# A change to a kernel

A Trainium2 kernel in raw Bass. Each change is traced through the code before it is run; then its result is given, and at the end why.

## The inputs

From the reference program:

~~~python
kernel_name = 'mk_flamingo_gated_d2_seqx_r8_3cdee5'
~~~

The reference program's inputs, by name, type and shape:

~~~text
x: float32 [8, 128, 128]
ctx_1024: float32 [8, 128, 128]
g_xattn: float32 [2]
g_ffn: float32 [2]
L0_xattn_w: float32 [1, 1, 128]
L0_xattn_u: float32 [1, 1, 128]
L0_ffn_Wr: float32 [128, 8]
L0_ffn_W1: float32 [8, 128, 512]
L0_ffn_b1: float32 [8, 512]
L0_ffn_W2: float32 [8, 512, 128]
L0_ffn_b2: float32 [8, 128]
L0_ffn_fw1: float32 [128, 512]
L0_ffn_fb1: float32 [512]
L0_ffn_fw2: float32 [512, 128]
L0_ffn_fb2: float32 [128]
L1_xattn_Wq: float32 [128, 128]
L1_xattn_bq: float32 [128]
L1_xattn_Wk: float32 [128, 128]
L1_xattn_bk: float32 [128]
L1_xattn_Wv: float32 [128, 128]
L1_xattn_bv: float32 [128]
L1_xattn_ln_g: float32 [128]
L1_xattn_ln_b: float32 [128]
L1_xattn_Wo: float32 [128, 128]
L1_xattn_bo: float32 [128]
L1_ffn_W1: float32 [512, 128]
L1_ffn_b1: float32 [512]
L1_ffn_W2: float32 [128, 512]
L1_ffn_b2: float32 [128]
L1_ffn_scale: float32 []
~~~

## The kernel

This version passes the check below. Parts that the changes do not touch are left out, as marked.

~~~python
from contextlib import ExitStack
import concourse.bass as bass
# ... lines 3 to 9 stand in the diff
FB = FF // P
NE = 8
FALL = NE
NF = NE + 1
CAP = max(int(1.25 * (4 * 256 * 2 / NE)), 4)
NH = 16
DH = D // NH
NL = 4
EPS = 1e-5
# ... lines 19 to 31 stand in the diff
C_L1B1 = C_B1 + NF * FB
NCOL = C_L1B1 + FB
S_KV, S_Q, S_O, S_R = 0, 2 * D, 3 * D, 4 * D
NSMALL = 4 * D + NE
# ... lines 36 to 86 stand in the diff
def flamingo_kernel(nc, ctxT, x_in, cols, gates, rows, small, w_up, w_down, b2, l1_up, l1_down, out):
    with ExitStack() as ctx:
        def sb(name, shape, dt=F32):
            return ctx.enter_context(nc.sbuf_tensor(name, shape, dt))
        def bank(name):
            return ctx.enter_context(nc.psum_tensor(name, [P, 512], F32))
        def sem(name):
            return ctx.enter_context(nc.semaphore(name))
        ctxT_sb = sb("ctxT_sb", [P, NB * P])
        x = sb("x", [P, NB, D])
        xn = sb("xn", [P, NB, D])
# ... lines 98 to 106 stand in the diff
        w1d = sb("w1d", [P, FB, D])
        ew = sb("ew", [P, 2])
        decay = sb("decay", [P, SCAN])
# ... lines 110 to 112 left out
        diag_u = sb("diag_u", [P, P])
# ... lines 114 to 132 stand in the diff
        top = sb("top", [P, NB, 8])
# ... lines 134 to 145 left out
        before = sb("before", [P, NE, NB + 1], BF16)
        coef = sb("coef", [P, NB, NF])
        coefT = sb("coefT", [NF, NB, P])
        q_sb = sb("q_sb", [P, 2, D])
        xT3 = sb("xT3", [P, 2, P])
        oT = sb("oT", [P, 2, P])
        xT5 = sb("xT5", [P, 2, P])
        en = sb("en", [P, 2, NH, NH])
        mx = sb("mx", [P, 2, NH])
        pr = sb("pr", [P, 2, NH, NH])
        sm = sb("sm", [P, 2, NH])
# ... lines 157 to 164 stand in the diff
        u_mask = decay[0:NL, 0:2 * NL * P].rearrange("p (i j t) -> p i j t", i=2, j=NL)
        hid1 = ctxT_sb[:, :].rearrange("p (i r t) -> p i r t", i=2, r=FB)
        work = [bank(f"ps_work{i}") for i in range(NWORK)]
        ps_num = bank("ps_num")
        ps_den = bank("ps_den")
        ps_turn = bank("ps_turn")
        ps_logit = bank("ps_logit")
        ps_rank = bank("ps_rank")
# ... lines 173 to 179 stand in the diff
        def place(n):
            return work_bank("down", n // CHUNK)[:, n % CHUNK * D:(n % CHUNK + 1) * D]
# ... lines 182 to 184 left out
        ld_ctx, ld_x, ld_col, ld_gate, ld_row, ld_small, ld_b2, ld_l1 = (
            sem(f"ld_{n}") for n in ("ctx", "x", "col", "gate", "row", "small", "b2", "l1"))
# ... lines 187 to 192 stand in the diff
        bn_ok, aggr_ok, ve_ok, rstd_ok, norm_ok = ([sem(f"{n}{i}") for i in range(5)] for n in (
            "bn_ok", "aggr_ok", "ve_ok", "rstd_ok", "norm_ok"))
        er_ok, mix_ps, dn_ok, rec_ok, mixed_ok, x1_ok = (
            sem(n) for n in ("er_ok", "mix_ps", "dn_ok", "rec_ok", "mixed_ok", "x1_ok"))
        turn_ps, xnT_ok, logit_ps, logit_ok = (sem(n) for n in ("turn_ps", "xnT_ok", "logit_ps", "logit_ok"))
        ch, egap_ok = sem("choose_step"), sem("egap_ok")
        rk, elig_ok, rank_ps = sem("rank_step"), sem("elig_ok"), sem("rank_ps")
        coef_ok, coefT_ps, coefT_ok = (
            sem(n) for n in ("coef_ok", "coefT_ps", "coefT_ok"))
        up_ps, up_ok, down_ps, sum_ok = (sem(n) for n in ("up_ps", "up_ok", "down_ps", "sum_ok"))
        T3_ps, T3_ok, q_ps, q_ok = (sem(n) for n in ("T3_ps", "T3_ok", "q_ps", "q_ok"))
        eprod_ok, ered_ok, max_ok, sub_ok, exp_ok, vprod_ok, soft_ok, rs_ok, vred_ok, att_ok = (
            sem(n) for n in ("eprod_ok", "ered_ok", "max_ok", "sub_ok", "exp_ok", "vprod_ok", "soft_ok", "rs_ok",
                             "vred_ok", "att_ok"))
        T4_ps, oT_ok, wo_ps, x3_ok, T5_ps, T5_ok = (
# ... lines 208 to 213 stand in the diff
            sp.dma_start(ctxT_sb[:, :], ctxT).then_inc(ld_ctx, 16)
# ... lines 215 to 227 stand in the diff
                sp.wait_ge(y_ok, t + 1)
                sp.dma_start(out[t, :, :], x[:, t, :]).then_inc(stored, 16)
            sp.wait_ge(stored, 16 * NB)
# ... lines 231 to 283 stand in the diff
            nc.scalar.activation(ew[:, :], col[:, C_W:C_U + 1], ACT.Exp).then_inc(ew_ok, 1)
            act.wait_ge(ld_ctx, 16)
            for g in range(NG):
# ... lines 287 to 298 stand in the diff
                        nc.scalar.copy(v_sb[:, t, :], work_bank("kv", t)[:, D:2 * D]).then_inc(kv_ok, 1)
# ... lines 300 to 318 stand in the diff
                    if t >= 2:
                        act.wait_ge(q_ps, t - 1)
                    nc.scalar.copy(xT3[:, t % 2, :], T3).then_inc(T3_ok, 1)
                elif name == "query":
                    t, = a
# ... lines 324 to 335 stand in the diff
                elif name == "turn5":
# ... lines 337 to 341 left out
                elif name == "up1":
# ... lines 343 to 349 left out
                    last.then_inc(hid1_ok, 1)
                elif name == "low2":
                    t, = a
# ... lines 353 to 360 stand in the diff
                if ready is not None:
                    dve.wait_ge(ready, count)
                for t in tiles:
                    last = nc.vector.bn_stats(bn[:, t, :], source(t))
                last.then_inc(bn_ok[i], 1)
                call = tiles[0] // len(tiles) + 1
                dve.wait_ge(bn_ok[i], call)
                for t in tiles:
                    last = nc.vector.bn_aggr(mv[:, i, t, :], bn[:, t, :])
                last.then_inc(aggr_ok[i], 1)
                dve.wait_ge(aggr_ok[i], call)
                a, b = tiles[0], tiles[-1] + 1
                nc.vector.tensor_scalar(ve[:, i, a:b], mv[:, i, a:b, 1], EPS, None, ALU.add).then_inc(ve_ok[i], 1)
            def norm(i, tiles, source, target):
                dve.wait_ge(rstd_ok[i], tiles[0] // len(tiles) + 1)
                for t in tiles:
                    last = nc.vector.tensor_scalar(target(t), source(t), mv[:, i, t, 0:1], rstd[:, i, t:t + 1],
                                                   ALU.subtract, ALU.mult)
                last.then_inc(norm_ok[i], 1)
            def x_tile(t):
# ... lines 381 to 397 stand in the diff
                nc.vector.tensor_tensor(seg(src, 0, g, 1), seg(src, 1, g, 1),
                                        ctxT_sb[:, :].rearrange("p (b s) -> p b s", s=P)[:, g * GT:(g + 1) * GT, :],
                                        ALU.mult).then_inc(ekv_ok, 1)
                a, b = g * GT * SEG, (g + 1) * GT * SEG
                back = slice(b, a, -1)
                for s in (1, 0):
                    if s == 0:
                        dve.wait_ge(ekv_ok, g + 1)
                    nc.vector.tensor_tensor_scan(fwd[:, s, a:b], decay[:, a:b], src[:, s, a:b], 0.0,
                                                 ALU.mult, ALU.add)
                    last = nc.vector.tensor_tensor_scan(bwd[:, s, back], decay[:, back], src[:, s, back], 0.0,
                                                        ALU.mult, ALU.add)
# ... lines 410 to 448 stand in the diff
                    last.then_inc(ch, 1)
# ... lines 450 to 458 left out
                    for i in range(2):
                        last = nc.vector.tensor_tensor(
                            hot[:, i, :, :], iota_e[:, :].unsqueeze(1).broadcast_to([P, NB, NE]),
                            topf[:, :, i:i + 1].broadcast_to([P, NB, NE]), ALU.is_equal)
                    last.then_inc(ch, 1)
# ... lines 464 to 469 stand in the diff
                    nc.vector.reciprocal(wt[:, 0, :], den2[:, :]).then_inc(ch, 1)
# ... lines 471 to 498 left out
                elif name == "coef":
# ... lines 500 to 504 left out
                    nc.vector.tensor_scalar(coef[:, :, FALL], over[:, :], tg[:, G_F0:G_F0 + 1], None,
                                            ALU.mult).then_inc(coef_ok, 1)
# ... lines 507 to 513 stand in the diff
                    dve.wait_ge(coef_ok, 1)
                    for n in range(c * CHUNK, (c + 1) * CHUNK):
# ... lines 516 to 521 left out
                elif name == "stat3":
                    t, = a
# ... lines 524 to 532 stand in the diff
                    nc.vector.tensor_reduce(e2.rearrange("p h g -> p (h g)"),
                                            eprod[t % 2].rearrange("p (e d) -> p e d", d=DH), AX_X,
# ... lines 535 to 540 left out
                elif name == "soft":
# ... lines 542 to 545 left out
                    nc.vector.reciprocal(rs[:, t % 2, :], sm[:, t % 2, :]).then_inc(rs_ok, 1)
# ... lines 547 to 552 stand in the diff
                    dve.wait_ge(rs_ok, t + 1)
# ... lines 554 to 566 left out
                elif name == "wo":
                    t, = a
# ... lines 569 to 575 stand in the diff
                    t, = a
                    if t == 0:
# ... lines 578 to 597 stand in the diff
                    nc.vector.scalar_tensor_tensor(x[:, t, :], Y5, tg[:, G_F1:G_F1 + 1], x[:, t, :],
                                                   ALU.mult, ALU.add).then_inc(y_ok, 1)
        @block.tensor
        def _(pe):
            mm = nc.tensor.matmul
            def bank_free(*item):
                n = WORK.index(item) - NWORK
                if n < 0:
                    return
                kind, *b = WORK[n]
# ... lines 608 to 626 stand in the diff
                elif name == "mix":
# ... lines 628 to 640 left out
                elif name == "rows":
                    g, = a
                    pe.wait_ge(norm_ok[1], g + 1)
                    if g:
                        pe.wait_ge(xnT_ok, g)
# ... lines 646 to 655 stand in the diff
                    d = ps_rank[:, e * NB:(e + 1) * NB]
# ... lines 657 to 659 left out
                elif name == "coef":
                    pe.wait_ge(coef_ok, 1)
                    for g in range(NG):
                        pe.wait_ge(coefT_ok, g) if g else pe.wait_ge(xnT_ok, NG)
                        for i in range(GT):
                            last = nc.tensor.transpose(ps_turn[0:NF, i * P:(i + 1) * P], coef[:, g * GT + i, :],
# ... lines 666 to 679 stand in the diff
                    for n in range(c * CHUNK, (c + 1) * CHUNK):
                        t, e = TERMS[n]
                        if e is None:
                            pe.wait_ge(ld_b2, 16)
                            pe.wait_ge(coefT_ok, NG)
# ... lines 685 to 693 stand in the diff
                    t, = a
# ... lines 695 to 712 left out
                elif name == "turn5":
                    t, = a
                    pe.wait_ge(norm_ok[4], t + 1)
                    if t:
                        pe.wait_ge(fac_ok, t)
                    nc.tensor.transpose(T5, xn[:, t, :], ident[:, :]).then_inc(T5_ps, 1)
# ... lines 719 to 727 stand in the diff
                    pe.wait_ge(fac_ok, t + 1)
# ... lines 729 to 731 left out
                    for j in range(FB):
                        d = ps_h1[:, j * P:(j + 1) * P]
                        mm(d, w1u[:, j * P:(j + 1) * P], xT5[:, t % 2, :], start=True, stop=False)
                        last = mm(d, even1[:, t % 2, :], u_mask[:, t % 2, j, :], start=False, stop=True)
                    last.then_inc(up1_ps, 1)
# ... lines 737 to 744 stand in the diff
                    if t:
# ... lines 746 to 755 stand in the diff
    from concourse.bass_utils import run_bass_kernel_spmd
# ... lines 757 to 759 left out
    w_up = np.concatenate([a["L0_ffn_W1"], a["L0_ffn_fw1"][None]]).transpose(1, 0, 2)
    w_down = np.concatenate([a["L0_ffn_W2"], a["L0_ffn_fw2"][None]]).reshape(NF, FB, P, D).transpose(2, 0, 1, 3)
    by_dim = a["L1_xattn_Wv"].reshape(NH, DH, D).transpose(1, 0, 2).reshape(D, D)
    arrays = {
# ... lines 764 to 769 left out
# ... lines 770 to 776 stand in the diff
        "w_down": w_down,
# ... lines 778 to 789 left out
~~~

## The check

Each version is built for the chip and then run in the instruction-level simulator with its race detector on. The run must end, and the outputs must be finite and agree with the reference within bounds. A version can fail by a data race, a semaphore race, a deadlock, NaN or inf, wrong values, a read of memory that it has not written, or a refusal by the build. The simulator fills memory that was never written with NaN and refuses most reads of bytes that still belong to an earlier tile.

## Change 1, to the kernel above

~~~diff
--- before.py
+++ after.py
@@ -3,7 +3,7 @@
 from concourse import mybir
 P = 128
 NB = 8
-GT = 4
+GT = 2
 NG = NB // GT
 D = 128
 FF = 512
@@ -19,13 +19,17 @@
 SEG = P + 1
 SCAN = NB * SEG + 1
 NTERM = NF + 1
-CHUNK = 4
+CHUNK = 2
+PAIRS = FB // 2
+HG = 5
+S_X, S_WT = 16.0, 256.0
 NWORK = 3
 INV_SQRT_D = float(D) ** -0.5
 ALU = mybir.AluOpType
 ACT = mybir.ActivationFunctionType
 F32 = mybir.dt.float32
 BF16 = mybir.dt.bfloat16
+F16 = mybir.dt.float16
 U32 = mybir.dt.uint32
 AX_X = mybir.AxisListType.X
 C_W, C_U, C_LNG, C_LNB, C_B1 = 0, 1, 2, 3, 4
@@ -36,51 +40,56 @@
 R_KV, R_Q, R_O, R_B2 = 0, 2 * D, 3 * D, 4 * D
 NROW = 5 * D
 G_X0, G_F0, G_X1, G_F1, G_SCALE = range(5)
-PIECES = ["stat3", "norm3", "turn3", "query", "eprod", "esum", "vprod", "soft", "vsum", "norm4", "turn4",
-          "wo", "norm5", "turn5", "lora", "up1", "low2", "down1"]
-LAG = [0, 2, 3, 4, 5, 10, 13, 14, 18, 21, 22, 23, 25, 26, 27, 29, 32, 34]
+PIECES = {"stat3": 0.5, "norm3": 2, "turn3": 2.5, "query": 3.5, "eprod": 4.5, "esum": 7, "vprod": 11, "soft": 13,
+          "vsum": 14, "norm4": 18, "turn4": 18.5, "wo": 20, "stat5": 21, "norm5": 23, "turn5": 23.5, "lora": 25,
+          "up1": 27, "low2": 30, "down1": 32}
+T_UP, T_DOWN = 0.64, 1.7
+FFNS = (FALL, *range(NE))
 def timeline():
     items = []
     at = 0.0
     def put(when, *item):
         items.append((when, len(items), item))
-    for g, n in ((0, -12), (1, -7)):
-        put(n, "mix", g)
-    put(-8, "kv", 1)
-    put(-13, "kv", 0)
-    put(-6, "rows", 0)
-    blocks = [("up", 0, e, j) for e in (FALL, *range(NE)) for j in range(FB)]
-    for i, b in enumerate(blocks):
-        if i == 8:
-            put(at, "rows", 1)
-        if i == 10:
-            put(at, "choose")
-        if i >= 13 and (i - 13) % 2 == 0 and (i - 13) // 2 < NE:
-            put(at, "rank", (i - 13) // 2)
-        if i == 31:
-            put(at, "coef")
-        put(at, *b)
-        at += 1
-    def down(t):
+    def up(g, ffns):
         nonlocal at
-        for n in range(t * NTERM, (t + 1) * NTERM):
-            at += 1
-            if (n + 1) % CHUNK == 0:
-                put(at, "down", n // CHUNK)
-        done = at + -((t + 1) * NTERM) % CHUNK
-        for piece, lag in zip(PIECES, LAG):
-            put(done + lag + 0.5, piece, t)
-    for t in range(GT):
-        down(t)
-    for e in (FALL, *range(NE)):
-        for j in range(FB):
-            put(at, "up", 1, e, j)
-            at += 1
-    for t in range(GT, NB):
-        down(t)
-    return [item for _, _, item in sorted(items, key=lambda x: x[:2])]
-NTH_UP = {(g, e): g * NF + i for g in range(NG) for i, e in enumerate((FALL, *range(NE)))}
-TERMS = [(t, e) for t in range(NB) for e in (None, FALL, *range(NE))]
+        for e in ffns:
+            for i in range(PAIRS):
+                put(at, "up", g, e, i)
+                at += T_UP
+    def down(c):
+        nonlocal at
+        put(at, "down", c)
+        at += T_DOWN
+        t, last = divmod(c + 1, NTERM // CHUNK)
+        if last == 0:
+            for piece, lag in PIECES.items():
+                put(at + lag, piece, t - 1)
+    head = [("split", FALL), ("scan", 0), ("kv", 0), ("scan", 1), ("mix", 0), ("stat1", 0), ("split", 0), ("scan", 2),
+            ("rows", 0), ("mix", 1), ("split", 1), ("stat1", 1)]
+    for i, item in enumerate(head):
+        put(i - 20, *item)
+    for when, *item in ((0.5, "scan", 3), (1, "rows", 1), (3, "mix", 2), (4, "stat1", 2), (6, "rows", 2),
+                        (8, "mix", 3), (9, "stat1", 3), (11, "rows", 3), (2, "kv", 1), (7, "kv", 2), (12, "kv", 3),
+                        *((2 + 1.5 * i, "split", 2 + i) for i in range(NE - 2)),
+                        (13, "choose"), (15, "choose2"), *((16.5 + 1.3 * e, "rank", e) for e in range(NE)), (27, "coef")):
+        put(when, *item)
+    up(0, FFNS)
+    up(1, FFNS)
+    at = max(at, 28.0)
+    per_tile = NTERM // CHUNK
+    for g in range(NG):
+        for c in range(per_tile):
+            down(2 * g * per_tile + c)
+        for c in range(per_tile):
+            down((2 * g + 1) * per_tile + c)
+            if g + 2 < NG:
+                up(g + 2, [e for _, e in TERMS[c * CHUNK:(c + 1) * CHUNK] if e is not None])
+    order = [item for _, _, item in sorted(items, key=lambda x: x[:2])]
+    for g in range(NG):
+        order.insert(order.index(("rows", g)) + 2, ("logits", g))
+    return order
+NTH_UP = {(g, e): g * NF + i for g in range(NG) for i, e in enumerate(FFNS)}
+TERMS = [(t, e) for t in range(NB) for e in (None, *FFNS)]
 TIMELINE = timeline()
 WORK = [("kv", t) if item[0] == "kv" else item for item in TIMELINE if item[0] in ("kv", "up", "down")
         for t in (range(item[1] * GT, item[1] * GT + GT) if item[0] == "kv" else (0,))]
@@ -98,9 +107,13 @@
         col = sb("col", [P, NCOL])
         gate = sb("gate", [P, 5])
         tg = sb("tg", [P, 4])
-        row = sb("row", [1, NROW])
+        row5 = sb("row5", [NROW // D, D])
+        row_part = sb("row_part", [NROW // D, 3, D], BF16)
+        row3 = sb("row3", [3, NROW], BF16)
         sw = sb("sw", [P, NSMALL])
-        wu = sb("wu", [P, NF, FF])
+        w_stage = sb("w_stage", [P, 3, FF])
+        wu = sb("wu", [P, 2, NF, FF], F16)
+        wr = sb("wr", [P, 2, NE], F16)
         wd = sb("wd", [P, NF, FB, D])
         b2_sb = sb("b2_sb", [NF, D])
         w1u = sb("w1u", [P, FF])
@@ -114,19 +127,21 @@
         ident = sb("ident", [P, P])
         tri = sb("tri", [P, P], BF16)
         ones_bf = sb("ones_bf", [P, P], BF16)
-        ones_row = sb("ones_row", [1, P])
+        ones3 = sb("ones3", [3, P], BF16)
         iota_e = sb("iota_e", [P, NE])
         minus_half = sb("minus_half", [P, NB])
         one8 = sb("one8", [P, NB])
         mask_s = sb("mask_s", [NL, NL, P])
+        mask16 = sb("mask16", [FB * NL, NL, P // NL])
+        pick = sb("pick", [P, FB, FB * NL])
         on = sb("on", [P, NB, D])
-        mixed = sb("mixed", [P, GT * D])
+        mixed = sb("mixed", [P, 2, GT * D])
         bn = sb("bn", [P, NB, 6])
         mv = sb("mv", [P, 5, NB, 2])
         ve = sb("ve", [P, 5, NB])
         rstd = sb("rstd", [P, 5, NB])
-        xnT = sb("xnT", [P, NB, P])
-        hid = sb("hid", [P, NF, FB, GT * P])
+        xnT = sb("xnT", [P, 2, NB, P], F16)
+        hid = sb("hid", [P, 2, NF, FB, GT * P])
         k_sb = sb("k_sb", [P, NB, D])
         v_sb = sb("v_sb", [P, NB, D])
         logit = sb("logit", [P, NB, NE])
@@ -157,8 +172,9 @@
         rs = sb("rs", [P, 2, NH])
         att = sb("att", [P, 2, D])
         even1 = sb("even1", [NL, 2, P])
-        even2 = sb("even2", [NL, 2, FB, NL, P // NL])
-        low = sb("low", [NL, 2, FB, P])
+        even2 = sb("even2", [FB * NL, 2, NL, P // NL])
+        odd2 = sb("odd2", [P, 2, FB * (FB * NL + NL)])
+        low = sb("low", [FB * NL, 2, P])
         eprod = [fwd[:, :, :].rearrange("p a s -> p (a s)")[:, 0:NH * NH * DH],
                  bwd[:, :, :].rearrange("p a s -> p (a s)")[:, 0:NH * NH * DH]]
         vprod = src[:, :, :].rearrange("p a s -> p (a s)")[:, 0:NH * NH * DH]
@@ -173,7 +189,8 @@
         ps_q, ps_o, ps_x5, ps_h1, ps_y = ps_num, ps_den, ps_turn, ps_logit, ps_rank
         T3, Q = ps_q[:, 0:P], ps_q[:, P:2 * P]
         T4, WO = ps_o[:, 0:P], ps_o[:, P:2 * P]
-        T5, FAC = ps_x5[:, 0:P], ps_x5[0:NL, P:4 * P]
+        T5, EVEN1, U1, EVEN2 = ps_x5[:, 0:P], ps_x5[0:NL, P:2 * P], ps_x5[0:NL, 2 * P:3 * P], \
+            ps_x5[0:FB * NL, 3 * P:3 * P + P // NL]
         Y5 = ps_y[:, 0:D]
         def work_bank(*item):
             return work[WORK.index(item) % NWORK]
@@ -187,6 +204,9 @@
         ld_up = [sem(f"ld_up{e}") for e in range(NF)]
         ld_dn = [sem(f"ld_dn{e}") for e in range(NF)]
         consts, zeroed, masks, mask_ok = sem("consts"), sem("zeroed"), sem("masks"), sem("mask_ok")
+        row_step, row3_ok, scaled, high_ok, split_ok, xhigh_ok, odd2_ok = (
+            sem(n) for n in ("row_step", "row3_ok", "scaled", "high_ok", "split_ok", "xhigh_ok", "odd2_ok"))
+        wr_step, eprod2_ok, vprod2_ok = sem("wr_step"), sem("eprod2_ok"), sem("vprod2_ok")
         ew_ok, tg_ok, ek_ok, decay_ok, diag_ok = (sem(n) for n in ("ew_ok", "tg_ok", "ek_ok", "decay_ok", "diag_ok"))
         ekv_ok, scan_ok = sem("ekv_ok"), sem("scan_ok")
         kv_ps, kv_ok = sem("kv_ps"), sem("kv_ok")
@@ -208,6 +228,25 @@
             sem(n) for n in ("T4_ps", "oT_ok", "wo_ps", "x3_ok", "T5_ps", "T5_ok"))
         fac_ps, fac_ok, up1_ps, hid1_ok, low_ps, low_ok, y_ps, y_ok, stored = (
             sem(n) for n in ("fac_ps", "fac_ok", "up1_ps", "hid1_ok", "low_ps", "low_ok", "y_ps", "y_ok", "stored"))
+        def query_key_products(ops, eng, t, h0, h1, done):
+            eng.wait_ge(q_ok, t + 1)
+            eng.wait_ge(kv_ok, t + 1)
+            if t >= 2:
+                eng.wait_ge(ered_ok, t - 1)
+            shape = [P, h1 - h0, NH, DH]
+            qv = q_sb[:, t % 2, h0 * DH:h1 * DH].rearrange("p (h g d) -> p h g d", h=h1 - h0, g=1).broadcast_to(shape)
+            kv = k_sb[:, t, :].rearrange("p (h g d) -> p h g d", h=1, g=NH).broadcast_to(shape)
+            ops.tensor_tensor(eprod[t % 2].rearrange("p (h g d) -> p h g d", h=NH, g=NH)[:, h0:h1, :, :], qv, kv,
+                              ALU.mult).then_inc(done, 1)
+        def weight_value_products(ops, eng, t, h0, h1, done):
+            eng.wait_ge(exp_ok, t + 1)
+            if t >= 1:
+                eng.wait_ge(vred_ok, t)
+            shape = [P, h1 - h0, DH, NH]
+            pv = pr[:, t % 2, h0:h1, :].unsqueeze(2).broadcast_to(shape)
+            vv = v_sb[:, t, :].rearrange("p (h d g) -> p h d g", h=1, g=NH).broadcast_to(shape)
+            ops.tensor_tensor(vprod.rearrange("p (h d g) -> p h d g", h=NH, d=DH)[:, h0:h1, :, :], pv, vv,
+                              ALU.mult).then_inc(done, 1)
         block = ctx.enter_context(nc.Block())
         @block.sync
         def _(sp):
@@ -215,13 +254,19 @@
             sp.dma_start(col[:, :], cols).then_inc(ld_col, 16)
             sp.dma_start(x[:, :, :].rearrange("p b d -> p (b d)"), x_in).then_inc(ld_x, 16)
             sp.dma_start(sw[:, :], small).then_inc(ld_small, 16)
-            sp.dma_start(row[:, :], rows).then_inc(ld_row, 16)
+            sp.dma_start(row5[:, :], rows).then_inc(ld_row, 16)
             sp.dma_start(gate[:, :], gates.broadcast_to([P, 5])).then_inc(ld_gate, 16)
-            for e in (FALL, *range(NE)):
-                sp.dma_start(wu[:, e, :], w_up[:, e, :]).then_inc(ld_up[e], 16)
+            for n, e in enumerate(FFNS[:3]):
+                sp.dma_start(w_stage[:, n, :], w_up[:, e, :]).then_inc(ld_up[e], 16)
+            sp.wait_ge(row_step, 5)
+            for i in range(3):
+                sp.dma_start(row3[i:i + 1, :], row_part[:, i, :]).then_inc(row3_ok, 16)
+            for n, e in enumerate(FFNS):
+                sp.dma_start(wd[:, e, :, :], w_down[:, e, :, :]).then_inc(ld_dn[e], 16)
+                if n + 3 < NF:
+                    sp.wait_ge(split_ok, n + 1)
+                    sp.dma_start(w_stage[:, n % 3, :], w_up[:, FFNS[n + 3], :]).then_inc(ld_up[FFNS[n + 3]], 16)
             sp.dma_start(b2_sb[:, :], b2).then_inc(ld_b2, 16)
-            for e in (FALL, *range(NE)):
-                sp.dma_start(wd[:, e, :, :], w_down[:, e, :, :]).then_inc(ld_dn[e], 16)
             sp.dma_start(w1u[:, :], l1_up).then_inc(ld_l1, 16)
             sp.dma_start(w1d[:, :, :], l1_down).then_inc(ld_l1, 16)
             for t in range(NB):
@@ -231,53 +276,60 @@
         @block.gpsimd
         def _(pool):
             nc.gpsimd.memset(ident[:, :], 0.0).then_inc(zeroed, 1)
-            nc.gpsimd.memset(ones_row[:, :], 1.0)
+            nc.gpsimd.memset(decay[:, :], 1.0).then_inc(zeroed, 1)
+            nc.gpsimd.memset(ones3[:, :], 1.0)
+            nc.gpsimd.memset(pick[:, :, :], 0.0)
+            nc.gpsimd.memset(odd2[:, :, :], 0.0)
+            nc.gpsimd.memset(mask16[:, :, :], 0.0)
             nc.gpsimd.memset(minus_half[:, :], -0.5)
             nc.gpsimd.memset(one8[:, :], 1.0)
             nc.gpsimd.memset(ones_bf[:, :], 1.0).then_inc(zeroed, 1)
             nc.gpsimd.memset(mask_s[:, :, :], 0.0).then_inc(zeroed, 1)
-            pool.wait_ge(zeroed, 3)
+            pool.wait_ge(zeroed, 4)
             nc.gpsimd.affine_select(out=ident[:, :], in_=ident[:, :], compare_op=ALU.not_equal, fill=1.0, base=0,
                                     pattern=[[-1, P]], channel_multiplier=1)
             nc.gpsimd.affine_select(out=tri[:, :], in_=ones_bf[:, :], compare_op=ALU.is_ge, fill=0.0, base=0,
                                     pattern=[[1, P]], channel_multiplier=-1)
             nc.gpsimd.affine_select(out=mask_s[:, :, :], in_=mask_s[:, :, :], compare_op=ALU.not_equal, fill=1.0,
                                     base=0, pattern=[[-1, NL], [0, P]], channel_multiplier=1)
+            for r in range(FB):
+                nc.gpsimd.affine_select(out=mask16[:, :, :], in_=mask16[:, :, :], compare_op=ALU.not_equal, fill=1.0,
+                                        base=-NL * r, pattern=[[-1, NL], [0, P // NL]],
+                                        channel_multiplier=1)
             nc.gpsimd.iota(iota_e[:, :], [[1, NE]], base=0, channel_multiplier=0,
                            allow_small_or_imprecise_dtypes=True).then_inc(consts, 1)
+            pool.wait_ge(consts, 1)
+            for r in range(FB):
+                last = nc.gpsimd.tensor_copy(pick[:, r, NL * r:NL * (r + 1)],
+                                             ident[:, 1 + 2 * NL:1 + 4 * NL:2])
+            last.then_inc(consts, 1)
             def root(i, a, b, count):
                 pool.wait_ge(ve_ok[i], count)
                 nc.gpsimd.tensor_tensor(rstd[:, i, a:b], ve[:, i, a:b], minus_half[:, 0:b - a],
                                         ALU.pow).then_inc(rstd_ok[i], 1)
             root(0, 0, NB, 1)
             for name, *a in TIMELINE:
-                if name == "rows":
+                if name == "split":
+                    n = FFNS.index(a[0])
+                    pool.wait_ge(ld_up[a[0]], 16)
+                    pool.wait_ge(high_ok, n + 1)
+                    nc.gpsimd.tensor_scalar(w_stage[:, n % 3, :], w_stage[:, n % 3, :], S_WT, None,
+                                            ALU.mult).then_inc(scaled, 1)
+                    pool.wait_ge(scaled, n + 1)
+                    nc.gpsimd.tensor_tensor(wu[:, 1, a[0], :], w_stage[:, n % 3, :], wu[:, 0, a[0], :],
+                                            ALU.subtract).then_inc(split_ok, 1)
+                elif name == "stat1":
                     root(1, GT * a[0], GT * a[0] + GT, a[0] + 1)
                 elif name == "stat3":
                     root(2, a[0], a[0] + 1, a[0] + 1)
                 elif name == "vsum":
                     root(3, a[0], a[0] + 1, a[0] + 1)
-                elif name == "wo":
+                elif name == "stat5":
                     root(4, a[0], a[0] + 1, a[0] + 1)
                 elif name == "eprod":
-                    t, = a
-                    pool.wait_ge(q_ok, t + 1)
-                    pool.wait_ge(kv_ok, t + 1)
-                    if t >= 2:
-                        pool.wait_ge(ered_ok, t - 1)
-                    qv = q_sb[:, t % 2, :].rearrange("p (h g d) -> p h g d", h=NH, g=1).broadcast_to([P, NH, NH, DH])
-                    kv = k_sb[:, t, :].rearrange("p (h g d) -> p h g d", h=1, g=NH).broadcast_to([P, NH, NH, DH])
-                    nc.gpsimd.tensor_tensor(eprod[t % 2].rearrange("p (h g d) -> p h g d", h=NH, g=NH), qv, kv,
-                                            ALU.mult).then_inc(eprod_ok, 1)
+                    query_key_products(nc.gpsimd, pool, a[0], 0, HG, eprod_ok)
                 elif name == "vprod":
-                    t, = a
-                    pool.wait_ge(exp_ok, t + 1)
-                    if t >= 1:
-                        pool.wait_ge(vred_ok, t)
-                    pv = pr[:, t % 2, :, :].unsqueeze(2).broadcast_to([P, NH, DH, NH])
-                    vv = v_sb[:, t, :].rearrange("p (h d g) -> p h d g", h=1, g=NH).broadcast_to([P, NH, DH, NH])
-                    nc.gpsimd.tensor_tensor(vprod.rearrange("p (h d g) -> p h d g", h=NH, d=DH), pv, vv,
-                                            ALU.mult).then_inc(vprod_ok, 1)
+                    weight_value_products(nc.gpsimd, pool, a[0], 0, HG, vprod_ok)
         @block.scalar
         def _(act):
             act.wait_ge(ld_col, 16)
@@ -287,12 +339,18 @@
                 nc.scalar.activation(seg(src, 1, g, 1),
                                      ctxT_sb[:, :].rearrange("p (b s) -> p b s", s=P)[:, g * GT:(g + 1) * GT, :],
                                      ACT.Exp).then_inc(ek_ok, 1)
+            act.wait_ge(ld_small, 16)
+            nc.scalar.activation(wr[:, 0, :], sw[:, S_R:S_R + NE], ACT.Copy, scale=S_WT).then_inc(wr_step, 1)
             act.wait_ge(ld_gate, 16)
             nc.scalar.activation(tg[:, :], gate[:, 0:4], ACT.Tanh).then_inc(tg_ok, 1)
             act.wait_ge(norm_ok[0], 1)
             nc.scalar.activation(on[:, :, :], xn[:, :, :], ACT.Exp, scale=-1.0).then_inc(er_ok, 1)
             for name, *a in TIMELINE:
-                if name == "kv":
+                if name == "split":
+                    act.wait_ge(ld_up[a[0]], 16)
+                    nc.scalar.activation(wu[:, 0, a[0], :], w_stage[:, FFNS.index(a[0]) % 3, :], ACT.Copy,
+                                         scale=S_WT).then_inc(high_ok, 1)
+                elif name == "kv":
                     for t in range(a[0] * GT, a[0] * GT + GT):
                         act.wait_ge(kv_ps, t + 1)
                         nc.scalar.copy(k_sb[:, t, :], work_bank("kv", t)[:, 0:D])
@@ -300,19 +358,24 @@
                 elif name == "rows":
                     g, = a
                     act.wait_ge(turn_ps, g + 1)
-                    nc.scalar.copy(xnT[:, g * GT:(g + 1) * GT, :].rearrange("p b t -> p (b t)"),
-                                   ps_turn[:, :]).then_inc(xnT_ok, 1)
-                elif name == "choose":
+                    nc.scalar.activation(xnT[:, 0, g * GT:(g + 1) * GT, :].rearrange("p b t -> p (b t)"),
+                                         ps_turn[:, 0:GT * P], ACT.Copy, scale=S_X).then_inc(xhigh_ok, 1)
+                elif name == "choose2":
                     act.wait_ge(ch, 3)
                     nc.scalar.activation(egap[:, :], gap[:, :], ACT.Exp).then_inc(egap_ok, 1)
                 elif name == "up":
-                    g, e, j = a
-                    n = NTH_UP[g, e] * FB + j
+                    g, e, i = a
+                    n = NTH_UP[g, e] * PAIRS + i
                     act.wait_ge(up_ps, n + 1)
-                    if g:
-                        act.wait_ge(down_ps, TERMS.index((GT - 1, e)) // CHUNK + 1)
-                    nc.scalar.activation(hid[:, e, j, :], work_bank("up", g, e, j)[:, :], ACT.Gelu,
-                                         bias=col[:, C_B1 + e * FB + j:C_B1 + e * FB + j + 1]).then_inc(up_ok, 1)
+                    if g >= 2:
+                        act.wait_ge(down_ps, TERMS.index((g * GT - GT - 1, e)) // CHUNK + 1)
+                    for k in range(2):
+                        j = 2 * i + k
+                        last = nc.scalar.activation(hid[:, g % 2, e, j, :],
+                                                    work_bank("up", g, e, i)[:, k * GT * P:(k + 1) * GT * P],
+                                                    ACT.Gelu, bias=col[:, C_B1 + e * FB + j:C_B1 + e * FB + j + 1],
+                                                    scale=1.0 / (S_X * S_WT))
+                    last.then_inc(up_ok, 1)
                 elif name == "turn3":
                     t, = a
                     act.wait_ge(T3_ps, t + 1)
@@ -324,12 +387,14 @@
                     act.wait_ge(q_ps, t + 1)
                     if t >= 2:
                         act.wait_ge(eprod_ok, t - 1)
+                        act.wait_ge(eprod2_ok, t - 1)
                     nc.scalar.copy(q_sb[:, t % 2, :], Q).then_inc(q_ok, 1)
                 elif name == "esum":
                     t, = a
                     act.wait_ge(sub_ok, t + 1)
                     if t >= 2:
                         act.wait_ge(vprod_ok, t - 1)
+                        act.wait_ge(vprod2_ok, t - 1)
                         act.wait_ge(soft_ok, t - 1)
                     nc.scalar.activation(pr[:, t % 2, :, :], en[:, t % 2, :, :], ACT.Exp,
                                          scale=INV_SQRT_D).then_inc(exp_ok, 1)
@@ -353,8 +418,7 @@
                     act.wait_ge(low_ps, t + 1)
                     if t >= 2:
                         act.wait_ge(y_ps, t - 1)
-                    nc.scalar.copy(low[:, t % 2, :, :].rearrange("p r t -> p (r t)"),
-                                   ps_h1[0:NL, :]).then_inc(low_ok, 1)
+                    nc.scalar.copy(low[:, t % 2, :], ps_h1[0:FB * NL, 0:P]).then_inc(low_ok, 1)
         @block.vector
         def _(dve):
             def stats(i, tiles, source, ready, count):
@@ -381,17 +445,14 @@
                 return x[:, t, :]
             def xn_tile(t):
                 return xn[:, t, :]
-            nc.vector.memset(decay[:, :], 1.0)
             nc.vector.memset(src[:, :, 0:SCAN:SEG], 0.0)
             nc.vector.memset(live[:, :], 1.0)
             nc.vector.memset(before[:, :, 0:1], 0.0).then_inc(masks, 1)
-            dve.wait_ge(masks, 1)
+            dve.wait_ge(zeroed, 2)
             nc.vector.memset(decay[:, 0:SCAN:SEG], 0.0).then_inc(masks, 1)
             dve.wait_ge(masks, 2)
             dve.wait_ge(ew_ok, 1)
             nc.vector.tensor_scalar(decay[:, :], decay[:, :], ew[:, 0:1], None, ALU.mult).then_inc(decay_ok, 1)
-            dve.wait_ge(consts, 1)
-            nc.vector.tensor_scalar(diag_u[:, :], ident[:, :], ew[:, 1:2], None, ALU.mult).then_inc(diag_ok, 1)
             dve.wait_ge(decay_ok, 1)
             def scans(g):
                 dve.wait_ge(ek_ok, g + 1)
@@ -410,39 +471,60 @@
                 last.then_inc(scan_ok, 1)
             def mixer(g):
                 ts = slice(g * GT, (g + 1) * GT)
+                m = mixed[:, g % 2, :]
                 dve.wait_ge(mix_ps, g + 1)
                 dve.wait_ge(er_ok, 1)
                 dve.wait_ge(tg_ok, 1)
-                if g:
-                    dve.wait_ge(x1_ok, g)
-                nc.vector.scalar_tensor_tensor(mixed[:, :], on[:, ts, :].rearrange("p b d -> p (b d)"), 1.0,
-                                               ps_den[:, :], ALU.add, ALU.mult).then_inc(dn_ok, 1)
+                if g >= 2:
+                    dve.wait_ge(x1_ok, g - 1)
+                nc.vector.scalar_tensor_tensor(m, on[:, ts, :].rearrange("p b d -> p (b d)"), 1.0,
+                                               ps_den[:, 0:GT * D], ALU.add, ALU.mult).then_inc(dn_ok, 1)
                 dve.wait_ge(dn_ok, g + 1)
-                nc.vector.reciprocal(mixed[:, :], mixed[:, :]).then_inc(rec_ok, 1)
+                nc.vector.reciprocal(m, m).then_inc(rec_ok, 1)
                 dve.wait_ge(rec_ok, g + 1)
-                nc.vector.scalar_tensor_tensor(mixed[:, :], ps_num[:, :], tg[:, G_X0:G_X0 + 1], mixed[:, :],
+                nc.vector.scalar_tensor_tensor(m, ps_num[:, 0:GT * D], tg[:, G_X0:G_X0 + 1], m,
                                                ALU.mult, ALU.mult).then_inc(mixed_ok, 1)
                 dve.wait_ge(mixed_ok, g + 1)
                 xg = x[:, ts, :].rearrange("p b d -> p (b d)")
-                nc.vector.tensor_tensor(xg, xg, mixed[:, :], ALU.add).then_inc(x1_ok, 1)
+                nc.vector.tensor_tensor(xg, xg, m, ALU.add).then_inc(x1_ok, 1)
             scans(0)
             dve.wait_ge(ld_x, 16)
             stats(0, list(range(NB)), x_tile, None, 0)
+            dve.wait_ge(consts, 1)
+            nc.vector.tensor_scalar(diag_u[:, :], ident[:, :], ew[:, 1:2], None, ALU.mult).then_inc(diag_ok, 1)
+            scans(1)
             norm(0, list(range(NB)), x_tile, xn_tile)
+            dve.wait_ge(ld_row, 16)
+            for i in range(3):
+                nc.vector.tensor_copy(row_part[:, i, :], row5[:, :]).then_inc(row_step, 1)
+                if i < 2:
+                    dve.wait_ge(row_step, 2 * i + 1)
+                    nc.vector.tensor_tensor(row5[:, :], row5[:, :], row_part[:, i, :],
+                                            ALU.subtract).then_inc(row_step, 1)
+                    dve.wait_ge(row_step, 2 * i + 2)
+            dve.wait_ge(wr_step, 1)
+            nc.vector.scalar_tensor_tensor(wr[:, 1, :], sw[:, S_R:S_R + NE], S_WT, wr[:, 0, :],
+                                           ALU.mult, ALU.subtract).then_inc(wr_step, 1)
             for name, *a in TIMELINE:
                 if name == "mix":
                     mixer(a[0])
-                    if a[0] == 0:
-                        scans(1)
+                elif name == "scan" and a[0] >= 2:
+                    scans(a[0])
+                elif name == "stat1":
+                    g, = a
+                    stats(1, list(range(g * GT, g * GT + GT)), x_tile, x1_ok, g + 1)
                 elif name == "rows":
                     g, = a
-                    tiles = list(range(g * GT, g * GT + GT))
-                    stats(1, tiles, x_tile, x1_ok, g + 1)
-                    norm(1, tiles, x_tile, xn_tile)
+                    norm(1, list(range(g * GT, g * GT + GT)), x_tile, xn_tile)
+                    dve.wait_ge(xhigh_ok, g + 1)
+                    nc.vector.scalar_tensor_tensor(
+                        xnT[:, 1, g * GT:(g + 1) * GT, :].rearrange("p b t -> p (b t)"), ps_turn[:, 0:GT * P], S_X,
+                        xnT[:, 0, g * GT:(g + 1) * GT, :].rearrange("p b t -> p (b t)"),
+                        ALU.mult, ALU.subtract).then_inc(xnT_ok, 1)
                 elif name == "choose":
                     dve.wait_ge(logit_ps, NG)
-                    nc.vector.tensor_copy(logit[:, :, :].rearrange("p b e -> p (b e)"),
-                                          ps_logit[:, 0:NB * NE]).then_inc(logit_ok, 1)
+                    nc.vector.tensor_scalar(logit[:, :, :].rearrange("p b e -> p (b e)"), ps_logit[:, 0:NB * NE],
+                                            1.0 / (S_X * S_WT), None, ALU.mult).then_inc(logit_ok, 1)
                     dve.wait_ge(logit_ok, 1)
                     for t in range(NB):
                         last = nc.vector.max(top[:, t, :], logit[:, t, :])
@@ -464,6 +546,7 @@
                     dve.wait_ge(ch, 5)
                     nc.vector.tensor_tensor(assign[:, :, :], hot[:, 0, :, :], hot[:, 1, :, :],
                                             ALU.add).then_inc(ch, 1)
+                elif name == "choose2":
                     dve.wait_ge(egap_ok, 1)
                     nc.vector.tensor_scalar(den2[:, :], egap[:, :], 1.0, None, ALU.add).then_inc(ch, 1)
                     dve.wait_ge(ch, 7)
@@ -507,7 +590,7 @@
                     for g in range(NG):
                         dve.wait_ge(coefT_ps, g + 1)
                         nc.vector.tensor_copy(coefT[:, g * GT:(g + 1) * GT, :].rearrange("p b t -> p (b t)"),
-                                              ps_turn[0:NF, :]).then_inc(coefT_ok, 1)
+                                              ps_turn[0:NF, 0:GT * P]).then_inc(coefT_ok, 1)
                 elif name == "down":
                     c, = a
                     dve.wait_ge(down_ps, c + 1)
@@ -524,9 +607,14 @@
                     stats(2, [t], x_tile, sum_ok, NTERM * (t + 1))
                 elif name == "norm3":
                     norm(2, [a[0]], x_tile, xn_tile)
+                elif name == "eprod":
+                    query_key_products(nc.vector, dve, a[0], HG, NH, eprod2_ok)
+                elif name == "vprod":
+                    weight_value_products(nc.vector, dve, a[0], HG, NH, vprod2_ok)
                 elif name == "esum":
                     t, = a
                     dve.wait_ge(eprod_ok, t + 1)
+                    dve.wait_ge(eprod2_ok, t + 1)
                     if t >= 2:
                         dve.wait_ge(exp_ok, t - 1)
                     e2 = en[:, t % 2, :, :]
@@ -547,6 +635,7 @@
                 elif name == "vsum":
                     t, = a
                     dve.wait_ge(vprod_ok, t + 1)
+                    dve.wait_ge(vprod2_ok, t + 1)
                     nc.vector.tensor_reduce(att[:, t % 2, :], vprod.rearrange("p (e g) -> p e g", g=NH), AX_X,
                                             ALU.add).then_inc(vred_ok, 1)
                     dve.wait_ge(vred_ok, t + 1)
@@ -569,7 +658,8 @@
                     dve.wait_ge(wo_ps, t + 1)
                     nc.vector.scalar_tensor_tensor(x[:, t, :], WO, tg[:, G_X1:G_X1 + 1], x[:, t, :],
                                                    ALU.mult, ALU.add).then_inc(x3_ok, 1)
-                    stats(4, [t], x_tile, x3_ok, t + 1)
+                elif name == "stat5":
+                    stats(4, [a[0]], x_tile, x3_ok, a[0] + 1)
                 elif name == "norm5":
                     norm(4, [a[0]], x_tile, xn_tile)
                 elif name == "lora":
@@ -578,20 +668,24 @@
                         dve.wait_ge(ld_gate, 16)
                         nc.vector.tensor_scalar(mask_s[:, :, :], mask_s[:, :, :],
                                                 gate[0:NL, G_SCALE:G_SCALE + 1], None, ALU.mult).then_inc(mask_ok, 1)
-                        dve.wait_ge(mask_ok, 1)
-                    dve.wait_ge(fac_ps, t + 1)
+                        nc.vector.tensor_scalar(mask16[:, :, :], mask16[:, :, :],
+                                                gate[0:FB * NL, G_SCALE:G_SCALE + 1], None,
+                                                ALU.mult).then_inc(mask_ok, 1)
+                        dve.wait_ge(mask_ok, 2)
                     if t >= 2:
                         dve.wait_ge(y_ps, t - 1)
-                    nc.vector.tensor_copy(even1[:, t % 2, :], FAC[:, 0:P])
-                    nc.vector.tensor_tensor(u_mask[:, t % 2, :, :],
-                                            FAC[:, 2 * P:3 * P].unsqueeze(1).broadcast_to([NL, NL, P]),
+                    dve.wait_ge(T5_ok, t + 1)
+                    nc.vector.tensor_copy(
+                        odd2[:, t % 2, :].rearrange("p (r s) -> p r s", r=FB)[:, :, 0:NL],
+                        xT5[:, t % 2, 2 + 2 * NL:2 + 4 * NL:2].unsqueeze(1).broadcast_to([P, FB, NL])
+                        ).then_inc(odd2_ok, 1)
+                    dve.wait_ge(fac_ps, t + 1)
+                    nc.vector.tensor_copy(even1[:, t % 2, :], EVEN1)
+                    nc.vector.tensor_tensor(u_mask[:, t % 2, :, :], U1.unsqueeze(1).broadcast_to([NL, NL, P]),
                                             mask_s[:, :, :], ALU.mult)
-                    nc.vector.tensor_tensor(
-                        even2[:, t % 2, :, :, :],
-                        FAC[:, P:2 * P].rearrange("p (o r) -> p r o", r=FB).unsqueeze(2).broadcast_to(
-                            [NL, FB, NL, P // NL]),
-                        mask_s[:, :, 0:P // NL].unsqueeze(1).broadcast_to([NL, FB, NL, P // NL]),
-                        ALU.mult).then_inc(fac_ok, 1)
+                    nc.vector.tensor_tensor(even2[:, t % 2, :, :],
+                                            EVEN2.unsqueeze(1).broadcast_to([FB * NL, NL, P // NL]),
+                                            mask16[:, :, :], ALU.mult).then_inc(fac_ok, 1)
                 elif name == "down1":
                     t, = a
                     dve.wait_ge(y_ps, t + 1)
@@ -608,19 +702,23 @@
                 if kind == "kv":
                     pe.wait_ge(kv_ok, b[0] + 1)
                 elif kind == "up":
-                    pe.wait_ge(up_ok, NTH_UP[b[0], b[1]] * FB + b[2] + 1)
+                    pe.wait_ge(up_ok, NTH_UP[b[0], b[1]] * PAIRS + b[2] + 1)
                 else:
                     pe.wait_ge(sum_ok, (b[0] + 1) * CHUNK)
             def project(dst, lhsT, w0, r0, n):
                 mm(dst, lhsT, sw[:, w0:w0 + n], start=True, stop=False)
-                return mm(dst, ones_row[:, :], row[:, r0:r0 + n], start=False, stop=True)
+                return mm(dst, ones3[:, :], row3[:, r0:r0 + n], start=False, stop=True)
+            def three(dst, parts_a, parts_b):
+                mm(dst, parts_a[0], parts_b[0], start=True, stop=False)
+                mm(dst, parts_a[0], parts_b[1], start=False, stop=False)
+                return mm(dst, parts_a[1], parts_b[0], start=False, stop=True)
             for name, *a in TIMELINE:
                 if name == "kv":
                     if a[0] == 0:
                         pe.wait_ge(ld_ctx, 16)
                         pe.wait_ge(ld_small, 16)
-                        pe.wait_ge(ld_row, 16)
-                        pe.wait_ge(consts, 1)
+                        pe.wait_ge(row3_ok, 48)
+                        pe.wait_ge(consts, 2)
                     for t in range(a[0] * GT, a[0] * GT + GT):
                         bank_free("kv", t)
                         project(work_bank("kv", t)[:, 0:2 * D], ctxT_sb[:, t * P:(t + 1) * P], S_KV, R_KV, 2 * D).then_inc(kv_ps, 1)
@@ -646,10 +744,13 @@
                     for i in range(GT):
                         last = nc.tensor.transpose(ps_turn[:, i * P:(i + 1) * P], xn[:, g * GT + i, :], ident[:, :])
                     last.then_inc(turn_ps, 1)
+                elif name == "logits":
+                    g, = a
                     pe.wait_ge(xnT_ok, g + 1)
+                    pe.wait_ge(wr_step, 2)
                     for t in range(g * GT, g * GT + GT):
-                        last = mm(ps_logit[:, t * NE:(t + 1) * NE], xnT[:, t, :], sw[:, S_R:S_R + NE],
-                                  start=True, stop=True)
+                        last = three(ps_logit[:, t * NE:(t + 1) * NE], (xnT[:, 0, t, :], xnT[:, 1, t, :]),
+                                     (wr[:, 0, :], wr[:, 1, :]))
                     last.then_inc(logit_ps, 1)
                 elif name == "rank":
                     e, = a
@@ -666,14 +767,18 @@
                                                        ident[:, :])
                         last.then_inc(coefT_ps, 1)
                 elif name == "up":
-                    g, e, j = a
-                    if j == 0:
-                        pe.wait_ge(ld_up[e], 16)
+                    g, e, i = a
+                    if i == 0:
+                        pe.wait_ge(split_ok, FFNS.index(e) + 1)
                         pe.wait_ge(xnT_ok, g + 1)
-                    bank_free("up", g, e, j)
-                    mm(work_bank("up", g, e, j)[:, :], wu[:, e, j * P:(j + 1) * P],
-                       xnT[:, g * GT:(g + 1) * GT, :].rearrange("p b t -> p (b t)"),
-                       start=True, stop=True).then_inc(up_ps, 1)
+                    bank_free("up", g, e, i)
+                    ts = slice(g * GT, (g + 1) * GT)
+                    rows = [xnT[:, k, ts, :].rearrange("p b t -> p (b t)") for k in range(2)]
+                    for k in range(2):
+                        c = slice((2 * i + k) * P, (2 * i + k + 1) * P)
+                        last = three(work_bank("up", g, e, i)[:, k * GT * P:(k + 1) * GT * P],
+                                     (wu[:, 0, e, c], wu[:, 1, e, c]), rows)
+                    last.then_inc(up_ps, 1)
                 elif name == "down":
                     c, = a
                     bank_free("down", c)
@@ -685,9 +790,9 @@
                             last = mm(place(n), coefT[:, t, :], b2_sb[:, :], start=True, stop=True)
                             continue
                         pe.wait_ge(ld_dn[e], 16)
-                        pe.wait_ge(up_ok, (NTH_UP[t // GT, e] + 1) * FB)
+                        pe.wait_ge(up_ok, (NTH_UP[t // GT, e] + 1) * PAIRS)
                         for j in range(FB):
-                            last = mm(place(n), hid[:, e, j, t % GT * P:(t % GT + 1) * P], wd[:, e, j, :],
+                            last = mm(place(n), hid[:, t // GT % 2, e, j, t % GT * P:(t % GT + 1) * P], wd[:, e, j, :],
                                       start=(j == 0), stop=(j == FB - 1))
                     last.then_inc(down_ps, 1)
                 elif name == "turn3":
@@ -719,9 +824,10 @@
                 elif name == "lora":
                     t, = a
                     pe.wait_ge(T5_ok, t + 1)
-                    mm(FAC[:, 0:P], ident[:, 1:1 + 2 * NL:2], xn[:, t, :], start=True, stop=True)
-                    mm(FAC[:, P:2 * P], ident[:, 1 + 2 * NL:1 + 4 * NL:2], xn[:, t, :], start=True, stop=True)
-                    mm(FAC[:, 2 * P:3 * P], xT5[:, t % 2, 2:2 + 2 * NL:2], xT5[:, t % 2, :],
+                    mm(EVEN1, ident[:, 1:1 + 2 * NL:2], xn[:, t, :], start=True, stop=True)
+                    for r in range(FB):
+                        mm(EVEN2, pick[:, r, :], xn[:, t, r:D:FB], start=(r == 0), stop=(r == FB - 1))
+                    mm(U1, xT5[:, t % 2, 2:2 + 2 * NL:2], xT5[:, t % 2, :],
                        start=True, stop=True).then_inc(fac_ps, 1)
                 elif name == "up1":
                     t, = a
@@ -737,8 +843,11 @@
                 elif name == "low2":
                     t, = a
                     pe.wait_ge(hid1_ok, t + 1)
-                    mm(ps_h1[0:NL, :], xT5[:, t % 2, 2 + 2 * NL:2 + 4 * NL:2],
-                       hid1[:, t % 2, :, :].rearrange("p r t -> p (r t)"), start=True, stop=True).then_inc(low_ps, 1)
+                    pe.wait_ge(odd2_ok, t + 1)
+                    for r in range(FB):
+                        last = mm(ps_h1[0:FB * NL, 0:P], odd2[:, t % 2, r * FB * NL:(r + 1) * FB * NL],
+                                  hid1[:, t % 2, r, :], start=(r == 0), stop=(r == FB - 1))
+                    last.then_inc(low_ps, 1)
                 elif name == "down1":
                     t, = a
                     pe.wait_ge(low_ok, t + 1)
@@ -746,10 +855,9 @@
                         pe.wait_ge(y_ok, t)
                     for r in range(FB):
                         mm(Y5, hid1[:, t % 2, r, :], w1d[:, r, :], start=(r == 0), stop=False)
-                    for r in range(FB):
-                        mm(Y5, low[:, t % 2, r, :], even2[:, t % 2, r, :, :].rearrange("p j o -> p (j o)"),
-                           start=False, stop=False)
-                    mm(Y5, ones_row[:, :], row[:, R_B2:R_B2 + D], start=False, stop=True).then_inc(y_ps, 1)
+                    mm(Y5, low[:, t % 2, :], even2[:, t % 2, :, :].rearrange("p j o -> p (j o)"),
+                       start=False, stop=False)
+                    mm(Y5, ones3[:, :], row3[:, R_B2:R_B2 + D], start=False, stop=True).then_inc(y_ps, 1)
 def kernel(**inputs):
     import numpy as np
     import concourse.bacc as bacc
@@ -770,7 +878,7 @@
         "gates": np.stack([a["g_xattn"][0], a["g_ffn"][0], a["g_xattn"][1], a["g_ffn"][1],
                            a["L1_ffn_scale"]]).reshape(1, 5),
         "rows": np.concatenate([a["L1_xattn_bk"], a["L1_xattn_bv"].reshape(NH, DH).T.reshape(D), a["L1_xattn_bq"],
-                                a["L1_xattn_bo"], a["L1_ffn_b2"]]).reshape(1, NROW),
+                                a["L1_xattn_bo"], a["L1_ffn_b2"]]).reshape(NROW // D, D),
         "small": np.concatenate([a["L1_xattn_Wk"].T, by_dim.T, a["L1_xattn_Wq"].T, a["L1_xattn_Wo"].T,
                                  a["L0_ffn_Wr"]], axis=1),
         "w_up": w_up,
~~~

### Trace

1. Hunks in order.
 - Constants: GT 4→2 (NG 4), CHUNK 2, PAIRS 2, HG 5, fp16 scales.
 - `timeline()`, `NTH_UP`, `TERMS`: new order, with "split", "scan", "stat1", "logits", "choose2", "stat5".
 - Buffers: `row5`, `row_part`, `row3`, `w_stage`, fp16 `wu`/`wr`/`xnT`, `ones3`, `mask16`, `pick`, `odd2`; `mixed` and `hid` double; `even2` and `low` reshaped; ps_x5 regions renamed.
 - Semaphores: `row_step`, `row3_ok`, `scaled`, `high_ok`, `split_ok`, `xhigh_ok`, `odd2_ok`, `wr_step`, `eprod2_ok`, `vprod2_ok`.
 - SP: staged weight loads and a row gather. Pool: new memsets, mask construction, weight split, partial products. ACT: high halves, scaled GELU. DVE: row splitting, low halves, the other products, `odd2`. PE: three-product matmuls, logits, compact LoRA. Host: `rows` as [5,128].

2. Space. Additions: `w_stage` 6144, `mask16` 512, `pick` 256, `odd2` 640, `wr` 32. Reductions: `even2` 3072, `low` 3072, `ones3` 256. The row buffers stay at 2560; `wu`, `hid` (73728), `xnT` and `mixed` keep their bytes. Net growth is 1184 bytes. The full total cannot be formed because several allocations are left out.

3. Timeline. `("split", FALL)` is at -20, `kv 0` at -18, `mix 0` at -16, `rows 0` at -12. Ups of group 0 run from 0 to 11.52. Split index 3 (expert 2) is at 2 and its up at 3.84; index 8 is at 9.5 and its up at 10.24. Downs start at 28, after `coef` at 27. Logits are inserted two places after each rows, so logits 3 precedes choose at 13. Does any wait point later in the order? `up(2, ...)` for chunk c is put after `down` of tile 1, chunk c, and ACT waits `TERMS.index((g * GT - GT - 1, e)) // CHUNK + 1`: for g=2, tile 1. It points backwards. For g=3 it is tile 3, also earlier.

4. Attention pieces, with tiles at least 8.5 apart. `lora` t at lag 25 needs `y_ps` of t-2: 32-17=15, earlier. `vprod` at 11 needs vsum of t-1: 14-8.5=5.5. `turn5` at 23.5 needs lora of t-1: 16.5. `esum` at 7 needs soft of t-2: -4. No cycle here.

5. Staging. SP loads slots 0..2, then waits `row_step, 5`. DVE gives three copies and two subtracts, hence 5, before its timeline begins. SP then reloads slot `n % 3` after `split_ok, n + 1`. That increment is on the Pool subtract, the last reader of the slot; ACT's read precedes through `high_ok`. Slots for n=0,2,5 are 0,2,2, matching `FFNS.index(e) % 3`. Pool's in-place scaling is followed by `pool.wait_ge(scaled, n + 1)` before the subtract reads it.

6. Row gather. `row3[i:i+1, :]` takes 640 bf16 from `row_part[:, i, :]`, [5,128]. Counts agree although shapes do not; the Trainium skill does not state a shape rule. PE waits `row3_ok, 48`, the full count of three DMAs. `project` then contracts 3 partitions of `ones3` with `row3`, both bf16. The shape mismatch leaves a small build risk.

7. fp16 path. ACT writes `xnT[:, 0]` and increments `xhigh_ok`; DVE waits for it, writes `xnT[:, 1]` from `ps_turn`, then increments `xnT_ok`. PE's next rows waits `xnT_ok, g`, so both PSUM reads are over. `three` computes a0b0+a0b1+a1b0, each group closed before the next start in the bank. Logits and GELU undo 16·256. `wr_step, 2` precedes logits.

8. Products. Pool writes heads 0..4, DVE 5..15 of `eprod[t % 2]`; esum waits both `eprod_ok` and `eprod2_ok`. The same holds for vprod. ACT's overwrite of `q_sb` waits both, and so does its overwrite of `pr`. DVE reading its own products is also covered by the wait on `eprod2_ok`.

9. LoRA indices. `odd2` blocks of 20 put data at 20r..20r+3; slice r starts at 16r, so its columns are 4r..4r+3. `pick[:, r, 4r:4r+4]` takes ident columns 9,11,13,15, so EVEN2 row 4r+l is right. `even2` is [16,4,32] and `low` is [16,128] for one matmul. EVEN1's group closes before EVEN2 starts. The next `turn5` waits `fac_ok, t`. These values agree with the old formulas.

10. `mask16`. The writers on Pool are `nc.gpsimd.memset(mask16[:, :, :], 0.0)`, ordered by `pool.wait_ge(zeroed, 4)`, then
`for r in range(FB): nc.gpsimd.affine_select(out=mask16[:, :, :], in_=mask16[:, :, :], ... base=-NL * r`.
Trip r=0 reads and writes all of partitions 0..15. Trip r=1 reads the same bytes as `in_` and rewrites them, and r=2, r=3 likewise. The values are right if each trip sees the previous one: p = 4r + j is filled with 1. Does anything order trip 1 after trip 0? No `then_inc` is on any of the four and no `pool.wait_ge` stands between them. The next increment is on `iota`, after all four.

11. Testing that against engine order. The Trainium skill's GPSIMD page says completion gates only what waits on the semaphore and does not hold back the next Pool instruction. It names stale reads for partitions of a different core; 0..15 belong to core 0 alone, so silicon is likely to give the right bytes. The check, though, has a race detector and needs an ordering edge. Elsewhere the code waits for its own Pool writes: `pool.wait_ge(zeroed, 4)` before the first selects, `pool.wait_ge(consts, 1)` before reading `ident`, `pool.wait_ge(scaled, n + 1)` on identical bytes in identical partitions. DVE does the same with `dn_ok` and `rec_ok`. The mask chain is the one same-engine read-after-write in the change without such an edge, and each pair also has a write over a write.

12. Remaining Pool constants. `pick` copies follow `consts, 1` and PE waits `consts, 2`. DVE's strided write of `decay` waits `zeroed, 2`, whose second increment is the decay memset. `odd2` is cleared before the increment that DVE sees through `consts, 1`. These close.

13. Weighing. Timeline, slots, indices and semaphore counts hold. The leading fault is the unwaited in-place chain on `mask16`, met at the very start on every schedule; it would be reported as a race on SBUF even where final values are right. The doubt is whether the detector accepts same-core Pool order. The DMA shape mismatch is a lesser build risk. The forecast is a data race on `mask16`.

Verdict before the run: it fails with a data race (chance of passing: 39 in 100).

### Result

The version failed with a data race.

~~~text
RaceCondition: Single-core race (core 0)
READ(mask16) without proper synchronization with prior op WRITE(mask16) which is Pool instruction #19, but this READ is only synchronized with Pool instructions through #14.
Prior Instruction I-126 :  PL TensorScalarAffineSelect out=[dt.float32@mask16_set:[[128, 16], [1, 128]]] in=[R[Pool_val_1065353216_127], dt.float32@mask16_set:[[128, 16], [1, 128]]] base=0 pattern=[[-1, 4], [0, 32]] channel_multiplier=1 compare_op=AluOpType.not_equal fill_value=nan 
Current Instruction I-129 :  PL TensorScalarAffineSelect out=[dt.float32@mask16_set:[[128, 16], [1, 128]]] in=[R[Pool_val_1065353216_130], dt.float32@mask16_set:[[128, 16], [1, 128]]] base=-4 pattern=[[-1, 4], [0, 32]] channel_multiplier=1 compare_op=AluOpType.not_equal fill_value=nan 
~~~

## Trying a fix

Step 10 found this fault: the message pairs trip r=0 (I-126, base=0) with trip r=1 (I-129, base=-4). I-129 reads `mask16`, which Pool instruction #19 wrote, while its synchronization reaches only #14. Each trip has to wait for the preceding one.

~~~diff
--- before.py
+++ after.py
@@ -296,5 +296,6 @@
                 nc.gpsimd.affine_select(out=mask16[:, :, :], in_=mask16[:, :, :], compare_op=ALU.not_equal, fill=1.0,
                                         base=-NL * r, pattern=[[-1, NL], [0, P // NL]],
-                                        channel_multiplier=1)
+                                        channel_multiplier=1).then_inc(zeroed, 1)
+                pool.wait_ge(zeroed, 5 + r)
             nc.gpsimd.iota(iota_e[:, :], [[1, NE]], base=0, channel_multiplier=0,
                            allow_small_or_imprecise_dtypes=True).then_inc(consts, 1)
~~~

The four memset increments bring `zeroed` to 4, and the trips bring it to 5, 6, 7 and 8. Each trip then waits for the previous write, so all three read-after-write pairs close. DVE's `dve.wait_ge(zeroed, 2)` stays sound, because the new increments come after the two it counts. No space is added. The remaining risk is a second race or a numerical fault behind this early stop, perhaps in left-out lines whose counts now meet GT 2. Chance of passing: 77 in 100.

The patched version passed the check.

The run confirms that the increments on `zeroed` and the waits for 5 to 8 order the chain, and that the row DMAs and space total pass this check; the patched version was not run on a chip. It cures the fault and keeps the change whole. The last wait, for 8, merely holds `iota` back and is not needed within the chain.

## Why change 1 failed

The deciding rule comes from the message: Pool program order alone does not place a read after an earlier Pool write to the same bytes. Before the change, each Pool select ran once, on bytes covered by the `zeroed` wait. Harm on a chip is unclear: all trips use partitions 0 to 15, hence one Q7 core. The Trainium skill's page "GPSIMD Engine Reference" reports stale reads across cores, yet separates data pushed from data landed.

The trace in hindsight. Step 10 decided it: it found the in-place selects with no increment or wait between them. Step 11 supplied the need for an edge; its remark that silicon is likely to give the right bytes is a guess that the result leaves open. The passing run settles step 6's shape doubt, since the patched version keeps the same `row3` DMAs. It also settles step 2's unformed space total and bears out step 11's claim that the mask chain was the only missing edge of its kind, as far as this check sees.

To carry over. When a change lets a GpSimd instruction read bytes that an earlier GpSimd instruction wrote, check that between the two stands an explicit drain, or a wait that counts an increment on the writer, or on a later GpSimd compute instruction ahead of that wait, or an increment of another engine that had itself waited for one of these. Where each trip of a loop reads what the trip before it wrote, a wait before the loop covers only the first trip.
